# Re-mapping tokens to partitions for the attention load, the scratch round trip and the FFN row layout, with a re-timed attention schedule

A Trainium2 kernel in raw Bass, reviewed for correctness before it was run.

## The reference

~~~python
import numpy as np
import jax
import jax.numpy as jnp
def _softmax(x, axis=-1):
    return jax.nn.softmax(x, axis=axis)
def _gelu(x):
    return jax.nn.gelu(x, approximate=True)
def _silu(x):
    return jax.nn.silu(x)
def _sigmoid(x):
    return jax.nn.sigmoid(x)
def _layernorm(x, axis=-1, eps=1e-05):
    m = jnp.mean(x, axis=axis, keepdims=True)
    v = jnp.var(x, axis=axis, keepdims=True)
    return (x - m) / jnp.sqrt(v + eps)
def _scatter_add(tgt, idx, src, axis=0):
    return tgt.at[idx].add(src)
def _segment_sum(src, seg, n):
    return jax.ops.segment_sum(src, seg, n)
kernel_name = 'mk_sandwich_d1_jaxref_r4_70ec3f'
def setup_inputs(seed: int=0):
    np.random.seed(seed)
    _w = jnp.asarray
    def _L0_attn_setup():
        import jax, jax.numpy as jnp
        import numpy as np
        from jax import lax
        SPLIT = 8
        DIM = 16
        EPS = 1e-05
        def _branch(q, k, v, cw, cb, H_sp, W_sp, Hg, Wg):
            B, N, C = q.shape
            hd = C
            scale = hd ** (-0.5)
            wsz = H_sp * W_sp
            nh, nw = (Hg // H_sp, Wg // W_sp)
            def part(t):
                t = t.reshape(B, nh, H_sp, nw, W_sp, C).transpose(0, 1, 3, 2, 4, 5)
                return t.reshape(-1, wsz, 1, hd).transpose(0, 2, 1, 3)
            vimg = v.reshape(B, nh, H_sp, nw, W_sp, C).transpose(0, 1, 3, 5, 2, 4)
            vimg = vimg.reshape(-1, C, H_sp, W_sp)
            lepe = lax.conv_general_dilated(vimg, cw, (1, 1), [(1, 1), (1, 1)], dimension_numbers=('NCHW', 'OIHW', 'NCHW'), feature_group_count=C)
            lepe = lepe + cb[None, :, None, None]
            lepe = lepe.reshape(-1, 1, hd, wsz).transpose(0, 1, 3, 2)
            vw = vimg.reshape(-1, 1, hd, wsz).transpose(0, 1, 3, 2)
            attn = jax.nn.softmax(part(q) * scale @ jnp.swapaxes(part(k), -1, -2), axis=-1)
            out = attn @ vw + lepe
            out = out.transpose(0, 2, 1, 3).reshape(B, nh, nw, H_sp, W_sp, C)
            out = out.transpose(0, 1, 3, 2, 4, 5).reshape(B, N, C)
            return out
        key = jax.random.key(seed)
        ks = jax.random.split(key, 8)
        B, H, W = (8, 512, 512)
        d = DIM
        h = d // 2
        return {'x': jax.random.normal(ks[0], (B, H, W), jnp.float32), 'qkv_w': jax.random.normal(ks[1], (d, 3 * d), jnp.float32) * d ** (-0.5), 'conv_w0': jax.random.normal(ks[2], (h, 1, 3, 3), jnp.float32) * 0.3, 'conv_b0': jax.random.normal(ks[3], (h,), jnp.float32) * 0.02, 'conv_w1': jax.random.normal(ks[4], (h, 1, 3, 3), jnp.float32) * 0.3, 'conv_b1': jax.random.normal(ks[5], (h,), jnp.float32) * 0.02, 'proj_w': jax.random.normal(ks[6], (d, d), jnp.float32) * d ** (-0.5), 'proj_b': jax.random.normal(ks[7], (d,), jnp.float32) * 0.02, 'ln_w': jnp.ones((d,), jnp.float32), 'ln_b': jnp.zeros((d,), jnp.float32)}
    _L0_attn_in = _L0_attn_setup()
    def _L0_ffn_setup():
        import jax, jax.numpy as jnp
        import numpy as np
        HIDDEN = 512
        INTER = 2048
        B, S = (4, 256)
        def _qmatmul(x, w_int8, scale):
            y = jnp.einsum('bsh,ho->bso', x, w_int8.astype(x.dtype))
            return y * scale
        key = jax.random.key(seed)
        ks = jax.random.split(key, 7)
        x = jax.random.normal(ks[0], (B, S, HIDDEN), dtype=jnp.float32)
        w_gate = jax.random.randint(ks[1], (HIDDEN, INTER), -128, 128, dtype=jnp.int32).astype(jnp.int8)
        w_up = jax.random.randint(ks[2], (HIDDEN, INTER), -128, 128, dtype=jnp.int32).astype(jnp.int8)
        w_down = jax.random.randint(ks[3], (INTER, HIDDEN), -128, 128, dtype=jnp.int32).astype(jnp.int8)
        s_gate = jax.random.uniform(ks[4], (INTER,), dtype=jnp.float32) * 0.02 + 0.001
        s_up = jax.random.uniform(ks[5], (INTER,), dtype=jnp.float32) * 0.02 + 0.001
        s_down = jax.random.uniform(ks[6], (HIDDEN,), dtype=jnp.float32) * 0.02 + 0.001
        return {'x': x, 'w_gate': w_gate, 'w_up': w_up, 'w_down': w_down, 's_gate': s_gate, 's_up': s_up, 's_down': s_down}
    _L0_ffn_in = _L0_ffn_setup()
    _d = {'L0_attn_x': _L0_attn_in['x'], 'L0_attn_qkv_w': _L0_attn_in['qkv_w'], 'L0_attn_conv_w0': _L0_attn_in['conv_w0'], 'L0_attn_conv_b0': _L0_attn_in['conv_b0'], 'L0_attn_conv_w1': _L0_attn_in['conv_w1'], 'L0_attn_conv_b1': _L0_attn_in['conv_b1'], 'L0_attn_proj_w': _L0_attn_in['proj_w'], 'L0_attn_proj_b': _L0_attn_in['proj_b'], 'L0_attn_ln_w': _L0_attn_in['ln_w'], 'L0_attn_ln_b': _L0_attn_in['ln_b'], 'L0_ffn_w_gate': _L0_ffn_in['w_gate'], 'L0_ffn_w_up': _L0_ffn_in['w_up'], 'L0_ffn_w_down': _L0_ffn_in['w_down'], 'L0_ffn_s_gate': _L0_ffn_in['s_gate'], 'L0_ffn_s_up': _L0_ffn_in['s_up'], 'L0_ffn_s_down': _L0_ffn_in['s_down']}
    _x0 = _d['L0_attn_x']
    _d['L0_attn_x'] = jax.random.normal(jax.random.fold_in(jax.random.key(seed), 1), (4, 1024, 512), dtype=_x0.dtype)
    del _x0
    return _d
def reference(L0_attn_x, L0_attn_qkv_w, L0_attn_conv_w0, L0_attn_conv_b0, L0_attn_conv_w1, L0_attn_conv_b1, L0_attn_proj_w, L0_attn_proj_b, L0_attn_ln_w, L0_attn_ln_b, L0_ffn_w_gate, L0_ffn_w_up, L0_ffn_w_down, L0_ffn_s_gate, L0_ffn_s_up, L0_ffn_s_down):
    def _L0_attn_ref(x, qkv_w, conv_w0, conv_b0, conv_w1, conv_b1, proj_w, proj_b, ln_w, ln_b):
        import jax, jax.numpy as jnp
        import numpy as np
        from jax import lax
        SPLIT = 8
        DIM = 16
        EPS = 1e-05
        def _branch(q, k, v, cw, cb, H_sp, W_sp, Hg, Wg):
            B, N, C = q.shape
            hd = C
            scale = hd ** (-0.5)
            wsz = H_sp * W_sp
            nh, nw = (Hg // H_sp, Wg // W_sp)
            def part(t):
                t = t.reshape(B, nh, H_sp, nw, W_sp, C).transpose(0, 1, 3, 2, 4, 5)
                return t.reshape(-1, wsz, 1, hd).transpose(0, 2, 1, 3)
            vimg = v.reshape(B, nh, H_sp, nw, W_sp, C).transpose(0, 1, 3, 5, 2, 4)
            vimg = vimg.reshape(-1, C, H_sp, W_sp)
            lepe = lax.conv_general_dilated(vimg, cw, (1, 1), [(1, 1), (1, 1)], dimension_numbers=('NCHW', 'OIHW', 'NCHW'), feature_group_count=C)
            lepe = lepe + cb[None, :, None, None]
            lepe = lepe.reshape(-1, 1, hd, wsz).transpose(0, 1, 3, 2)
            vw = vimg.reshape(-1, 1, hd, wsz).transpose(0, 1, 3, 2)
            attn = jax.nn.softmax(part(q) * scale @ jnp.swapaxes(part(k), -1, -2), axis=-1)
            out = attn @ vw + lepe
            out = out.transpose(0, 2, 1, 3).reshape(B, nh, nw, H_sp, W_sp, C)
            out = out.transpose(0, 1, 3, 2, 4, 5).reshape(B, N, C)
            return out
        B, H, W = x.shape
        Hg, Wg = (H // 4, W // 4)
        C = DIM
        tok = x.reshape(B, H * W // C, C)
        qkv = (tok @ qkv_w).reshape(B, -1, 3, C)
        q, k, v = (qkv[:, :, 0], qkv[:, :, 1], qkv[:, :, 2])
        h = C // 2
        x1 = _branch(q[..., :h], k[..., :h], v[..., :h], conv_w0, conv_b0, 1, SPLIT, Hg, Wg)
        x2 = _branch(q[..., h:], k[..., h:], v[..., h:], conv_w1, conv_b1, SPLIT, 1, Hg, Wg)
        att = jnp.concatenate([x1, x2], axis=-1) @ proj_w + proj_b
        mu = att.mean(-1, keepdims=True)
        var = ((att - mu) ** 2).mean(-1, keepdims=True)
        normed = (att - mu) * lax.rsqrt(var + EPS) * ln_w + ln_b
        tok = tok + normed
        return jnp.transpose(tok, (0, 2, 1)).reshape(B, H, W)
    def _L0_ffn_ref(x, w_gate, w_up, w_down, s_gate, s_up, s_down):
        import jax, jax.numpy as jnp
        import numpy as np
        HIDDEN = 512
        INTER = 2048
        B, S = (4, 256)
        def _qmatmul(x, w_int8, scale):
            y = jnp.einsum('bsh,ho->bso', x, w_int8.astype(x.dtype))
            return y * scale
        gate = jax.nn.silu(_qmatmul(x, w_gate, s_gate))
        up = _qmatmul(x, w_up, s_up)
        fuse = gate * up
        return _qmatmul(fuse, w_down, s_down)
    x = L0_attn_x
    x = x + _layernorm(_L0_attn_ref(_layernorm(x, axis=-1), L0_attn_qkv_w, L0_attn_conv_w0, L0_attn_conv_b0, L0_attn_conv_w1, L0_attn_conv_b1, L0_attn_proj_w, L0_attn_proj_b, L0_attn_ln_w, L0_attn_ln_b), axis=-1)
    x = x + _layernorm(_L0_ffn_ref(_layernorm(x, axis=-1), L0_ffn_w_gate, L0_ffn_w_up, L0_ffn_w_down, L0_ffn_s_gate, L0_ffn_s_up, L0_ffn_s_down), axis=-1)
    return x
_drawn_inputs = setup_inputs
def setup_inputs(seed=0):
    import zlib
    import numpy as np
    out = dict(_drawn_inputs(seed))
    spreads = {'L0_attn_ln_w': (1.0, 0.2), 'L0_attn_ln_b': (0.0, 0.8)}
    factors = {'L0_attn_conv_b0': 5.989, 'L0_attn_conv_b1': 8.0, 'L0_attn_proj_b': 7.786}
    for name, (base, spread) in spreads.items():
        noise = np.random.default_rng([zlib.crc32(name.encode()), seed]).standard_normal(out[name].shape)
        drawn = base * np.exp(spread * noise) if base else spread * noise
        out[name] = jnp.asarray(drawn.astype(out[name].dtype))
    for name, factor in factors.items():
        out[name] = (out[name] * factor).astype(out[name].dtype)
    return out
~~~

## The kernel before

This version passed the check below.

Parts that the change does not touch are left out, as marked.

~~~python
from contextlib import ExitStack
import concourse.bass as bass
from concourse import mybir
P = 128
B, H, W = 4, 1024, 512
C = 16
HB = C // 2
WIN = 8
INTER = 2048
EPS = 1e-5
ROWS = 512
TILES = B * H // ROWS
NCH = ROWS // (4 * WIN)
EDGE = W // 2
SLICES = 2
NQ = ROWS // P
KB = W // P
MB = INTER // P
QKVL = 4 * P
XSCALE = 2.0 ** 10
SOFTMAX_SCALE = HB ** -0.5
F32 = mybir.dt.float32
F16 = mybir.dt.float16
I8 = mybir.dt.int8
I32 = mybir.dt.int32
ALU = mybir.AluOpType
ACT = mybir.ActivationFunctionType
AX = mybir.AxisListType
UNITS = 4
FIRST_CONSTS = 3
LATER = 9
CASTS = 3 * KB
SETUP_POOL = 5
LAG = 3
SPLITS = 4
ATT_LINKS = 19
def sandwich_kernel(nc, x, qkv_w, conv_w0, conv_b0, conv_w1, conv_b1, proj_w, proj_b, ln_w, ln_b,
                    w_gate, w_up, w_down, s_gate, s_up, s_down, scratch, out):
    with ExitStack() as ctx:
        def sb(name, shape, dt=F32):
            return ctx.enter_context(nc.sbuf_tensor(name, shape, dt))
        def pb(name, shape=(P, 512), dt=F32):
            return ctx.enter_context(nc.psum_tensor(name, list(shape), dt))
        def sem(name):
            return ctx.enter_context(nc.semaphore(name))
# ... lines 46 to 78 left out
        xl = sb("xl", [P, SLICES, WIN, P])
        prod = sb("prod", [P, 2, 4 * WIN * WIN * HB])
        sum4 = sb("sum4", [P, 2, 1024])
        probs = sb("probs", [P, 2, WIN, WIN, WIN])
        smax = sb("smax", [P, 2 * WIN * WIN])
        ssum = sb("ssum", [P, 2 * WIN * WIN])
        attn = sb("attn", [P, 2, WIN, WIN, HB])
        catt = sb("catt", [P, 2, 4, P])
        cent = sb("cent", [P, WIN, WIN, C])
        csq = catt[:].rearrange("p u h (t c) -> p (u h) t c", c=C)
        cvar = sb("cvar", [P, WIN * WIN])
        crs = sb("crs", [P, WIN * WIN])
        ratt = sb("ratt", [P, C, WIN, C])
        early = ratt[:].rearrange("p c h t -> p (c h t)")
        wsm = early[0:C, 0:3 * C]
        wvt = early[0:C, 3 * C:6 * C].rearrange("p (f c) -> p f c", f=3)
        filt = early[0:C, P:P + 2 * HB * 9].rearrange("p (b n) -> p b n", b=2)
        pws = early[0:C, 3 * P:3 * P + C]
        cbr = early[0:C, 4 * P:5 * P]
        spread = early[0:C, 5 * P:6 * P]
        tapped = early[:, 6 * P:7 * P].rearrange("p (s t c) -> p s t c", s=2, t=WIN)
        o1 = sb("o1", [P, NQ, W])
        xr = sb("xr", [P, NQ, W])
        x1 = sb("x1", [P, NQ, W])
        fst = sb("fst", [P, NQ, 6])
        fmv = sb("fmv", [P, 3, NQ, 2])
# ... lines 105 to 181 left out
        fhi_done = sem("fhi_done")
        flo_done = sem("flo_done")
        down_done = sem("down_done")
        y_chain = sem("y_chain")
        acc_read = sem("acc_read")
        y_stats = sem("y_stats")
        y_pool = sem("y_pool")
        y_rs = sem("y_rs")
        y_norm = sem("y_norm")
        y_sum = sem("y_sum")
        x1_done = sem("x1_done")
        s_out = sem("s_out")
        x_att = x.rearrange("b (s k h a) (e w) -> (b s) e a k h w", s=2, k=NCH, h=WIN, a=4, e=2)
        x_ffn = x.rearrange("b (hi lo s k g) n -> b s lo k hi (g n)", hi=HB, lo=2, s=2, g=2)
        out_ffn = out.rearrange("b (hi lo s k g) n -> b s lo k hi (g n)", hi=HB, lo=2, s=2, g=2)
        r_store = scratch.rearrange("t k c (h a e w) -> t e a k (c h) w", h=WIN, a=4, e=2)
        r_load = scratch.rearrange("t k (hi lo) n -> t (k hi) (lo n)", lo=2)
        def bank(i):
            return ps_q if i % 2 == 0 else ps_t
        def bank_read(i):
            return q_read if i % 2 == 0 else t_read
        def need(eng, s, value):
            if not (isinstance(value, int) and value <= 0):
                eng.wait_ge(s, value)
        def uses_of(step):
            if step[0] in ("xt_transpose", "cat_transpose"):
                return 1, 0
            if step[0] in ("proj", "ln1_fin"):
                return 0, 1
            if step[0] in ("qkv", "fx_transpose"):
                return (0, 1) if step[2] % 2 == 0 else (1, 0)
            return 0, 0
        def uses(steps):
            return [sum(uses_of(s)[i] for s in steps) for i in (0, 1)]
        def attention_steps(ahead):
            p, a, b, c = (1, 0), (1, 1), (2, 0), (2, 1)
            plan = [
                (2, ("qk", a, 0)), (3, ("cat_transpose", p, 0)), (4, ("cat_transpose", p, 1)), (5, ("ln1_stats", 2)),
                (6, ("proj", p, 0)), (7, ("proj", p, 1)), (7, ("qk", a, 1)), (8, ("ln1_fin", 2)),
                (9, ("square", p, 0)), (9, ("square", p, 1)), (10, ("qk", a, 2)), (11, ("cent_var", p)),
                (11, ("ln1_apply", 2, 0)), (12, ("cent_std", p)), (12, ("ln1_apply", 2, 1)), (12, ("qk", a, 3)),
                (13, ("cent_out", p)), (13, ("xt_transpose", b, 0)), (14, ("xt_transpose", b, 1)), (14, ("softmax", a)),
                (16, ("qkv", b, 0)), (16, ("exp", a)), (16, ("pv", a, 0)), (17, ("qkv", b, 1)),
                (17, ("qkv", b, 2)), (18, ("pv", a, 1)), (18, ("qkv", b, 3)), (19, ("qkv", b, 4)), (20, ("pv", a, 2)),
                (20, ("qkv", b, 5)), (21, ("pv", a, 3)), (21, ("qkv", b, 6)), (22, ("qkv", b, 7)),
                (23, ("token_bias", b)), (23, ("pv_sum", a, 2)), (23, ("pv_sum", a, 3)), (23, ("attn_out", a)),
                (24, ("load_xr", 1)),
                (25, ("qk", b, 0)), (25, ("cat_transpose", a, 0)), (26, ("cat_transpose", a, 1)), (26, ("qk", b, 1)),
                (27, ("proj", a, 0)), (28, ("proj", a, 1)), (28, ("qk", b, 2)),
                (29, ("square", a, 0)), (29, ("square", a, 1)), (29, ("cent_var", a)), (29, ("xt_transpose", c, 0)),
                (30, ("cent_std", a)), (30, ("xt_transpose", c, 1)), (30, ("qk", b, 3)), (31, ("cent_out", a)),
                (31, ("att_store", 1)), (32, ("qkv", c, 0)), (33, ("softmax", b)), (33, ("qkv", c, 1)),
                (34, ("qkv", c, 2)), (35, ("exp", b)), (35, ("pv", b, 0)), (35, ("qkv", c, 3)), (36, ("pv", b, 1)),
                (36, ("qkv", c, 4)), (37, ("qkv", c, 5)), (38, ("pv", b, 2)), (38, ("qkv", c, 6)),
                (39, ("qkv", c, 7)), (39, ("token_bias", c)), (39, ("load_xb", 3)), (40, ("ffn_norm1", 1)),
                (41, ("norm1_add", 1)), (42, ("ffn_norm2", 1)), (44, ("pv", b, 3)),
                (45, ("norm2_apply", 1))]
            return [(slot, s) for slot, s in plan if ahead or s[1] not in (2, 3, b, c)]
        def body_steps(first_half=True, ahead=True, before=True):
            plan = attention_steps(ahead) if first_half else []
            if not before:
                p = (1, 0)
                plan = [(0, ("pv", p, 2)), (1, ("pv", p, 3)), (2, ("pv_sum", p, 2)), (3, ("pv_sum", p, 3)),
                        (3, ("attn_out", p))] \
                    + [(max(slot, 5), step) for slot, step in plan]
            else:
                plan = [(0, ("attn_out", (1, 0)))] * first_half \
                    + [(1, ("finish", -1)), (8, ("finish_apply", -1)), (15, ("finish_add", -1, 0)),
                       (17, ("finish_add", -1, 1))] + plan
            plan.append((20, ("keep_x1", 0)))
# ... lines 252 to 268 left out
        START = [("load_xb", 0), ("ln1_stats", 0), ("blocks", 0), ("ln1_fin", 0), ("scales", 0), ("ln1_apply", 0, 0), ("ln1_apply", 0, 1)] \
# ... lines 270 to 279 left out
        BEFORE = [("qk", a, 0), ("cat_transpose", p, 0), ("cat_transpose", p, 1), ("ln1_stats", 1), ("proj", p, 0),
# ... lines 281 to 294 left out
        FIRST = body_steps(before=False)
        MIDDLE = body_steps()
# ... lines 297 to 315 left out
                used[:] = [before[i] + n[i] * (t - 1) for i in (0, 1)]
                run(MIDDLE, t)
            used[:] = [before[i] + n[i] * (TILES - 4) for i in (0, 1)]
            run(MIDDLE, TILES - 3)
            run(LAST2, TILES - 2)
            run(LAST1, TILES - 1)
        block = ctx.enter_context(nc.Block())
        @block.sync
        def _(sp):
            def load_xb(t, *_):
                need(sp, xt_tr, 4 * t)
                need(sp, xl_done, 4 * t)
                for e in range(2):
                    for a in range(4):
                        p0 = 64 * e + 16 * a
                        if isinstance(t, int):
                            src = x_att[t, e, a]
                        else:
                            src = x_att[bass.ds(t, 1), e, a].rearrange("o k h w -> (o k) h w")
                        sp.dma_start(xb[p0:p0 + NCH], src).then_inc(s_xb, 16)
            def load_xr(t, *_):
                need(sp, x1_done, t)
                if isinstance(t, int) and t == 0:
                    sp.wait_ge(w_cast, 2 * KB)
                for lo in range(2):
                    if isinstance(t, int):
                        src = x_ffn[t // 2, t % 2, lo]
                    else:
                        src = x_ffn[bass.ds(t // 2, 1), bass.ds(t % 2, 1), lo].rearrange("b s k hi n -> (b s k) hi n")
                    dst = xr[:, 2 * lo:2 * lo + 2, :].rearrange("p q n -> p (q n)")
                    sp.dma_start(dst, src).then_inc(s_xr, 16)
            def att_store(t, *_):
                if isinstance(t, int) and t == 0:
                    sp.wait_ge(w_cast, CASTS)
                need(sp, ratt_done, 2 * t + 2)
                for e in range(2):
                    for a in range(4):
                        p0 = 64 * e + 16 * a
                        if isinstance(t, int):
                            dst = r_store[t, e, a]
                        else:
                            dst = r_store[bass.ds(t, 1), e, a].rearrange("o k s w -> (o k) s w")
                        if (e, a) == (1, 0):
                            if isinstance(t, int) and t == 1:
                                sp.wait_ge(fx_tr, KB)
                            need(sp, s_out, 32 * (t - 1))
                        sp.dma_start(dst, ratt[p0:p0 + NCH].rearrange("p c h w -> p (c h) w")).then_inc(s_ratt, 16)
                sp.wait_ge(s_ratt, 128 * t + 128)
                src = r_load[t] if isinstance(t, int) else r_load[bass.ds(t, 1)].rearrange("o p n -> (o p) n")
                sp.dma_start(o1[:].rearrange("p q n -> p (q n)"), src).then_inc(s_o1, 16)
            def finish_add(t, lo, *_):
                sp.wait_ge(y_sum, NQ * t + 2 * lo + 2)
                if isinstance(t, int):
                    dst = out_ffn[t // 2, t % 2, lo]
                else:
                    dst = out_ffn[bass.ds(t // 2, 1), bass.ds(t % 2, 1), lo].rearrange("b s k hi n -> (b s k) hi n")
                sp.dma_start(dst, y[:, 2 * lo:2 * lo + 2, :].rearrange("p q n -> p (q n)")).then_inc(s_out, 16)
            load_xb(0)
            sp.wait_ge(s_const2, 16 * LATER)
            for staged, w, loaded in zip((x1, xr, o1), (w_gate, w_up, w_down), s_wload):
                rows = w.shape[0] // P
                sp.dma_start(staged[:].rearrange("p q n -> p (q n)").bitcast(I32).rearrange("p (k n) -> p k n", k=rows),
                             w.rearrange("(k p) n -> p k n", p=P)).then_inc(loaded, 16)
            def load_later(t, *_):
                if not (isinstance(t, int) and t == 0):
                    load_xb(t)
            walk(sp, {"load_xb": load_later, "load_xr": load_xr, "att_store": att_store, "finish_add": finish_add})
            sp.wait_ge(s_out, 32 * TILES)
            sp.wait_ge(s_ratt, 128 * TILES)
        @block.tensor
        def _(pe):
            def ln1_fin(t, ut, uq):
                if isinstance(t, int) and t == 0:
                    pe.wait_ge(blocks_done, 1)
                pe.wait_ge(ln1_stats, t + 1)
                need(pe, q_read, uq)
                nc.tensor.matmul(ps_q[:, 0:2 * WIN], pair[:], mv[:].rearrange("p h s -> p (h s)"),
                                 start=True, stop=True).then_inc(ln1_pair, 1)
            def xt_transpose(at, u, ut, uq):
                t, g = at
                pe.wait_ge(xn_done, 2 * t + u + 1)
# ... lines 397 to 399 left out
                mm.then_inc(xt_tr, 1)
            def qkv(at, h, ut, uq):
                need(pe, bank_read(h), uq if h % 2 == 0 else ut)
                if h == 0:
# ... lines 404 to 414 left out
            def cat_transpose(at, u, ut, uq):
# ... lines 416 to 420 left out
                mm.then_inc(cat_tr, 1)
            def proj(at, u, ut, uq):
                if isinstance(at[0], int) and at == (0, 0):
                    pe.wait_ge(scales_set, 1)
# ... lines 425 to 429 left out
            def fx_transpose(t, k, ut, uq):
                pe.wait_ge(fx_done, NQ * t + NQ)
                need(pe, bank_read(k), uq if k % 2 == 0 else ut)
                for q in range(NQ):
                    mm = nc.tensor.transpose(bank(k)[:, P * q:P * q + P], o1[:, q, P * k:P * k + P], ident[:])
                mm.then_inc(fx_tr, 1)
            def gate_or_up(ps, w, done):
                for k in range(KB):
# ... lines 438 to 464 left out
            def scales(t, ut, uq):
# ... lines 466 to 472 left out
                nc.tensor.matmul(ps_acc[2][:, 0:1], ones[:], top[0:1, 2:3], start=True, stop=True).then_inc(top_all, 1)
            pe.wait_ge(setup_pool, SETUP_POOL)
            todo = {"ln1_fin": ln1_fin, "xt_transpose": xt_transpose, "qkv": qkv, "cat_transpose": cat_transpose,
                    "proj": proj, "fx_transpose": fx_transpose, "gate": gate, "up": up, "down": down,
# ... lines 477 to 485 left out
        def _(act):
            def ln1_apply(t, u, ut, uq):
                if u == 0:
                    act.wait_ge(ln1_rs, t + 1)
# ... lines 490 to 492 left out
                a.then_inc(xn_done, 1)
            def xt_transpose(at, u, ut, uq):
                t, g = at
                act.wait_ge(xt_tr, 4 * t + 2 * g + u + 1)
                nc.scalar.activation(xt[:, 4 * u:4 * u + 4, :].rearrange("p h r -> p (h r)"), ps_t[:],
                                     ACT.Copy).then_inc(t_read, 1)
            def qkv(at, h, ut, uq):
                t, g = at
                act.wait_ge(qkv_done, WIN * (2 * t + g) + h + 1)
                if h == 0:
                    need(act, cat_tr, 2 * (2 * t + g) - 2)
                nc.scalar.activation(qkvl[:, g, h, :], bank(h)[:], ACT.Copy).then_inc(bank_read(h), 1)
            def exp(at, ut, uq):
                t, g = at
                act.wait_ge(sub_done, 2 * t + g + 1)
                pr = probs[:].rearrange("p b w i j -> p (b w i j)")
                nc.scalar.activation(pr, pr, ACT.Exp, scale=SOFTMAX_SCALE).then_inc(exp_done, 1)
            def cat_transpose(at, u, ut, uq):
# ... lines 511 to 513 left out
                nc.scalar.activation(catt[:, u].rearrange("p h r -> p (h r)"), ps_t[:], ACT.Copy).then_inc(t_read, 1)
            def square(at, u, ut, uq):
                act.wait_ge(q_read, uq)
                part = slice(4 * u, 4 * u + 4)
# ... lines 518 to 524 left out
            def fx_transpose(t, k, ut, uq):
                act.wait_ge(fx_tr, KB * t + k + 1)
                nc.scalar.activation(xhi[:, k, :], bank(k)[:], ACT.Copy).then_inc(xhi_done, 1)
            def cent_std(at, ut, uq):
                n = 2 * at[0] + at[1]
                act.wait_ge(cvar_done, n + 1)
                need(act, cn_done, n)
                nc.scalar.activation(crs[:], cvar[:], ACT.Sqrt, bias=epsc[:]).then_inc(crs_done, 1)
            def cast(t, i, ut, uq):
# ... lines 534 to 538 left out
                dst = (wg[:].rearrange("p k n -> p (k n)"), wu[:].rearrange("p k n -> p (k n)"),
                       wd[:].rearrange("p m n -> p (m n)"))[w]
                nc.scalar.activation(dst[:, part], staged[:, part], ACT.Copy).then_inc(w_cast, 1)
            def gate(t, m, ut, uq):
                if isinstance(t, int) and t == 0 and m == 0:
# ... lines 544 to 573 left out
            for dst, src in ((lnb, ln_b), (pbias, proj_b), (lnw, ln_w), (sdown, s_down)):
                n = src.shape[0]
                act.dma_start(dst[:], src.rearrange("(o n) -> o n", o=1).broadcast_to([P, n])).then_inc(s_const2, 16)
            for dst, src in ((sgate, s_gate), (sup, s_up)):
                act.dma_start(dst[:], src.rearrange("(m p) -> p m", p=P),
# ... lines 579 to 585 left out
        def _(pool):
            def inv_std(rs, nb, var, negmean, eps, chain, base, done):
                n = rs.shape[1]
                nc.gpsimd.tensor_tensor(rs, var, eps[:, 0:n], ALU.add).then_inc(chain, 1)
                pool.wait_ge(chain, base + 1)
                nc.gpsimd.tensor_tensor(rs, rs, neghalf[:, 0:n], ALU.pow).then_inc(chain, 1)
                pool.wait_ge(chain, base + 2)
                nc.gpsimd.tensor_tensor(nb, negmean, rs, ALU.mult).then_inc(done, 1)
            def ln1_fin(t, ut, uq):
                pool.wait_ge(ln1_var, t + 1)
                pool.wait_ge(q_read, uq + 1)
                inv_std(ln1[:, 2, :], ln1[:, 3, :], ln1[:, 0, :], ln1[:, 1, :], eps1, ln1_pool, 2 * t, ln1_rs)
            def token_bias(at, ut, uq):
                t, g = at
                pool.wait_ge(xn_done, 2 * t + 2)
                need(pool, ratt_done, 2 * t + g - 1)
                src = xb[:, :, P * g:P * g + P].rearrange("p h (t c) -> p h t c", c=C)
# ... lines 603 to 606 left out
            def halve(n, u, stage):
                pool.wait_ge(prod_done, 2 * UNITS * n + UNITS * stage + u + 1)
                return prod[:, u % 2, :], sum4[:, u % 2, :]
            def sum4_free(n, u, stage):
                links = [2, 4, 6, 8, 12, 14, 16, 18]
                i = UNITS * stage + u - 2
                need(pool, att_chain, ATT_LINKS * n + links[i] if i >= 0 else ATT_LINKS * (n - 1) + links[i])
            def qk(at, u, ut, uq):
                t, g = at
                n = 2 * t + g
# ... lines 617 to 619 left out
                nc.gpsimd.tensor_tensor(dst.rearrange("p (s c) -> p s c", c=4), s[:, :, 0:4], s[:, :, 4:8],
                                        ALU.add).then_inc(half_done, 1)
            def pv(at, u, ut, uq):
                t, g = at
                n = 2 * t + g
# ... lines 625 to 629 left out
            def attn_add(at, ut, uq):
                t, g = at
                pool.wait_ge(att_chain, ATT_LINKS * (2 * t + g) + 19)
                cat = qkvl[:, g, :, 3 * P:4 * P].rearrange("p h (t c) -> p h t c", c=C)
                nc.gpsimd.tensor_tensor(cat[:, :, :, 0:HB], cat[:, :, :, 0:HB], attn[:, 0], ALU.add)
                cat1 = cat[:, :, :, HB:C].rearrange("p h t c -> p t h c")
                nc.gpsimd.tensor_tensor(cat1, cat1, attn[:, 1], ALU.add).then_inc(cat_done, 1)
            def cent_out(at, ut, uq):
                t, g = at
                n = 2 * t + g
                pool.wait_ge(cn_done, n + 1)
                nc.gpsimd.tensor_tensor(cent[:].rearrange("p h t c -> p (h t) c"),
                                        cent[:].rearrange("p h t c -> p (h t) c"),
                                        lnw[:, None, :].broadcast_to([P, WIN * WIN, C]), ALU.mult).then_inc(lnw_chain, 1)
                pool.wait_ge(lnw_chain, n + 1)
                pool.wait_ge(xl_done, 2 * n + 2)
                if g == 0:
                    need(pool, s_ratt, 128 * t)
                nc.gpsimd.tensor_tensor(ratt[:, :, :, WIN * g:WIN * g + WIN].rearrange("p c h t -> p h t c"),
                                        cent[:], xl[:, g].rearrange("p h (t c) -> p h t c", c=C),
                                        ALU.add).then_inc(ratt_done, 1)
            def ffn_norm1(t, ut, uq):
                pool.wait_ge(f_stats, 2 * t + 1)
                need(pool, x1_done, t)
                inv_std(frs[:, 0, 0, :], frs[:, 0, 1, :], fmv[:, 0, :, 1], fmv[:, 0, :, 0], eps1, f_pool, 4 * t, f_rs)
            def ffn_norm2(t, ut, uq):
                pool.wait_ge(f_stats, 2 * t + 2)
                inv_std(frs[:, 1, 0, :], frs[:, 1, 1, :], fmv[:, 1, :, 1], fmv[:, 1, :, 0], epsx, f_pool, 4 * t + 2,
                        f_rs)
            def finish(t, ut, uq):
                pool.wait_ge(y_stats, t + 1)
                inv_std(frs[:, 2, 0, :], frs[:, 2, 1, :], fmv[:, 2, :, 1], fmv[:, 2, :, 0], eps1, y_pool, 2 * t, y_rs)
            def finish_add(t, u, ut, uq):
                pool.wait_ge(x1_done, t + 1)
                for q in range(2 * u, 2 * u + 2):
                    pool.wait_ge(y_norm, NQ * t + q + 1)
                    nc.gpsimd.tensor_tensor(y[:, q, :], y[:, q, :], x1[:, q, :], ALU.add).then_inc(y_sum, 1)
            def fuse_lo(t, m, ut, uq):
                pool.wait_ge(fhi_done, MB * t + m + 1)
                need(pool, down_done, MB * t + m + 1 - SPLITS)
                nc.gpsimd.tensor_tensor(flo[:, m % SPLITS, :], fuse[:, m % 2, :], fhi[:, m % SPLITS, :],
                                        ALU.subtract).then_inc(flo_done, 1)
            for const, value in ((ident, 0.0), (pair, 0.0), (spread, 0.0), (tokens, 1.0), (neghalf, -0.5), (eps1, EPS),
                                 (epsx, EPS * XSCALE ** -2), (epsc, EPS * C)):
                nc.gpsimd.memset(const[:], value).then_inc(pool_zero, 1)
            pool.wait_ge(pool_zero, 8)
            nc.gpsimd.affine_select(out=ident[:], in_=ident[:], compare_op=ALU.not_equal, fill=1.0, base=0,
                                    pattern=[[-1, P]], channel_multiplier=1).then_inc(setup_pool, 1)
            spread3 = spread.rearrange("p (t c) -> p t c", c=C)
            nc.gpsimd.affine_select(out=spread3, in_=spread3, compare_op=ALU.not_equal, fill=1.0, base=0,
                                    pattern=[[0, WIN], [-1, C]], channel_multiplier=1).then_inc(setup_pool, 1)
            nc.gpsimd.affine_select(out=tokens[:], in_=tokens[:], compare_op=ALU.is_ge, fill=0.0, base=C,
                                    pattern=[[-C, WIN + 2]], channel_multiplier=1).then_inc(pool_zero, 1)
            pool.wait_ge(pool_zero, 9)
            nc.gpsimd.affine_select(out=tokens[:], in_=tokens[:], compare_op=ALU.is_ge, fill=0.0, base=-1,
                                    pattern=[[C, WIN + 2]], channel_multiplier=-1).then_inc(tokens_done, 1)
            for i, off in enumerate((0, 64, -64)):
                if i:
                    pool.wait_ge(setup_pool, 2 + i)
                nc.gpsimd.affine_select(out=pair[:], in_=pair[:], compare_op=ALU.not_equal, fill=0.5, base=off,
                                        pattern=[[-1, P]], channel_multiplier=1).then_inc(setup_pool, 1)
            def token_bias_first(at, ut, uq):
                if isinstance(at[0], int) and at == (0, 0):
                    pool.wait_ge(s_const2, 16 * LATER)
                token_bias(at, ut, uq)
            def cent_out_first(at, ut, uq):
                if isinstance(at[0], int) and at == (0, 0):
                    pool.wait_ge(lnw_done, 1)
                cent_out(at, ut, uq)
            walk(pool, {"ln1_fin": ln1_fin, "token_bias": token_bias_first, "qk": qk, "pv": pv, "attn_out": attn_add,
                        "cent_out": cent_out_first, "ffn_norm1": ffn_norm1,
                        "ffn_norm2": ffn_norm2, "finish": finish, "finish_add": finish_add, "fuse_lo": fuse_lo})
        @block.vector
        def _(dve):
            def mean_var(st, n, mean, var, chain, base, done, sign, scale=1.0):
                dve.wait_ge(chain, base + 1)
                nc.vector.tensor_tensor(mean, st[:, :, 1], st[:, :, 4], ALU.add)
                nc.vector.tensor_tensor(st[:, :, 0], st[:, :, 1], st[:, :, 4], ALU.subtract)
                nc.vector.tensor_tensor(st[:, :, 3], st[:, :, 2], st[:, :, 5], ALU.add).then_inc(chain, 1)
                dve.wait_ge(chain, base + 2)
                nc.vector.tensor_scalar(mean, mean, 0.5 * sign, None, ALU.mult)
                nc.vector.scalar_tensor_tensor(st[:, :, 0], st[:, :, 0], 0.25 * scale, st[:, :, 0], ALU.mult,
                                               ALU.mult).then_inc(chain, 1)
                dve.wait_ge(chain, base + 3)
                nc.vector.scalar_tensor_tensor(var, st[:, :, 3], scale / n, st[:, :, 0], ALU.mult,
                                               ALU.add).then_inc(done, 1)
            def ln1_stats_(t, ut, uq):
                dve.wait_ge(s_xb, 128 * t + 128)
                for h in range(WIN):
                    a = nc.vector.bn_stats(bst[:, h, :], xb[:, h, :])
# ... lines 720 to 733 left out
            def products(at, u, stage, left, right):
# ... lines 735 to 741 left out
                a.then_inc(prod_done, 1)
            def reduce_unit(at, u, stage, dst):
                t, g = at
                n = 2 * t + g
# ... lines 746 to 750 left out
                else:
                    a = sum4[:, u % 2, :].rearrange("p (w jc) -> p w jc", jc=4 * HB)
                    lo, hi, one, two = a[:, :, 0:2 * HB], a[:, :, 2 * HB:], a[:, :, 0:HB], a[:, :, HB:2 * HB]
                nc.vector.tensor_tensor(lo, lo, hi, ALU.add).then_inc(att_chain, 1)
                dve.wait_ge(att_chain, link)
                nc.vector.tensor_tensor(dst, one, two, ALU.add).then_inc(att_chain, 1)
            def scores_at(u):
                return probs[:, u // 2, 4 * (u % 2):4 * (u % 2) + 4].rearrange("p w i j -> p (w i j)")
            def attn_at(u):
                return attn[:, u // 2, 4 * (u % 2):4 * (u % 2) + 4].rearrange("p w i c -> p (w i) c")
            def qk(at, u, ut, uq):
                t, g = at
                if u == 0 or u == 1 and isinstance(t, int) and at == (0, 0):
# ... lines 764 to 767 left out
                products(at, u, 0,
                         lambda g, br, w: window(g, 0, br, w)[:, :, None, :].broadcast_to([P, WIN, WIN, HB]),
                         lambda g, br, w: window(g, 1, br, w)[:, None, :, :].broadcast_to([P, WIN, WIN, HB]))
            def softmax(at, ut, uq):
                t, g = at
                n = 2 * t + g
# ... lines 774 to 779 left out
                nc.vector.tensor_tensor(pr, pr, smax[:, :, None].broadcast_to([P, 2 * WIN * WIN, WIN]),
                                        ALU.subtract).then_inc(sub_done, 1)
            def pv(at, u, ut, uq):
                t, g = at
                n = 2 * t + g
# ... lines 785 to 793 left out
                if u == 1:
# ... lines 795 to 797 left out
                    nc.vector.reciprocal(ssum[:], ssum[:])
            def pv_sum(at, u, ut, uq):
                reduce_unit(at, u, 1, attn_at(u))
            def attn_out(at, ut, uq):
                t, g = at
                n = 2 * t + g
                dve.wait_ge(att_chain, ATT_LINKS * n + 18)
                o = attn[:].rearrange("p b w i c -> p (b w i) c")
                nc.vector.tensor_tensor(o, o, ssum[:, :, None].broadcast_to([P, 2 * WIN * WIN, HB]),
                                        ALU.mult).then_inc(att_chain, 1)
            def proj(at, u, ut, uq):
                t, g = at
                dve.wait_ge(proj_done, 2 * (2 * t + g) + u + 1)
                need(dve, ratt_done, 2 * t + g)
                nc.vector.tensor_tensor(cent[:, 4 * u:4 * u + 4].rearrange("p h t c -> p (h t) c"),
                                        ps_q[:].rearrange("p (s c) -> p s c", c=C),
                                        bproj[:, None, :].broadcast_to([P, 4 * WIN, C]), ALU.add).then_inc(q_read, 1)
            def cent_var(at, ut, uq):
                t, g = at
                dve.wait_ge(sq_done, 2 * (2 * t + g) + 2)
                nc.vector.tensor_reduce(cvar[:], csq.rearrange("p h t c -> p (h t) c"), AX.X,
                                        ALU.add).then_inc(cvar_done, 1)
            def cent_out(at, ut, uq):
                t, g = at
                dve.wait_ge(crs_done, 2 * t + g + 1)
                nc.vector.reciprocal(crs[:], crs[:]).then_inc(crs_chain, 1)
                dve.wait_ge(crs_chain, 2 * t + g + 1)
                c = cent[:].rearrange("p h t c -> p (h t) c")
                nc.vector.tensor_tensor(c, c, crs[:, :, None].broadcast_to([P, WIN * WIN, C]),
                                        ALU.mult).then_inc(cn_done, 1)
            def row_stats(src, i, st, chain, base, done, scale=1.0):
                for q in range(NQ):
                    a = nc.vector.bn_stats(st[:, q, :], src[:, q, :])
                a.then_inc(chain, 1)
                mean_var(st, W, fmv[:, i, :, 0], fmv[:, i, :, 1], chain, base, done, -1.0, scale)
            def ffn_norm1(t, ut, uq):
                dve.wait_ge(s_o1, 16 * (t + 1))
                row_stats(o1, 0, fst, f_chain, 6 * t, f_stats)
            def norm1_add(t, ut, uq):
                dve.wait_ge(f_rs, 2 * t + 1)
                dve.wait_ge(s_xr, 32 * t + 32)
                for q in range(NQ):
                    nc.vector.scalar_tensor_tensor(xr[:, q, :], o1[:, q, :], frs[:, 0, 0, q:q + 1], xr[:, q, :],
                                                   ALU.mult, ALU.add).then_inc(xr_sum, 1)
            def ffn_norm2(t, ut, uq):
                dve.wait_ge(xr_sum, NQ * t + NQ)
                row_stats(xr, 1, fst, f_chain, 6 * t + 3, f_stats, XSCALE ** -2)
            def fx_transpose(t, k, ut, uq):
                dve.wait_ge(xhi_done, KB * t + k + 1)
                nc.vector.tensor_tensor(xlo[:, k, :], bank(k)[:], xhi[:, k, :],
                                        ALU.subtract).then_inc(bank_read(k), 1)
# ... lines 849 to 854 left out
            def finish(t, ut, uq):
                dve.wait_ge(down_done, MB * t + MB)
                if not (isinstance(t, int) and t == TILES - 1):
                    dve.wait_ge(fx_tr, KB * (t + 2))
                else:
                    dve.wait_ge(s_out, 32 * t)
                for q in range(NQ):
                    nc.vector.tensor_tensor(y[:, q, :], ps_acc[q][:], sdown[:], ALU.mult).then_inc(acc_read, 1)
                dve.wait_ge(acc_read, NQ * t + NQ)
                row_stats(y, 2, yst, y_chain, 3 * t, y_stats)
            nc.vector.memset(ones[:], 1.0).then_inc(wvt_done, 1)
# ... lines 866 to 871 left out
            for br in range(2):
                f = filt[:, br, :].rearrange("p (c f) -> p f c", f=9)
                part = slice(HB * br, HB * br + HB)
                nc.vector.tensor_tensor(wvt[:, :, part],
                                        wsm[:, None, 2 * C + HB * br:2 * C + HB * br + HB].broadcast_to([C, 3, HB]),
                                        f[:, 3:6, :] if br == 0 else f[:, 1:8:3, :], ALU.mult).then_inc(wvt_done, 1)
            def blocks(t, ut, uq):
                dve.wait_ge(rows_spread, 1)
                dve.wait_ge(tokens_done, 1)
                rows = ps_acc[0][:, 0:6 * C].rearrange("p (f c) -> p f c", c=C)
                def marked(dst, f, chans, s):
                    n = chans.stop - chans.start
                    return nc.vector.tensor_tensor(dst, rows[:, f, None, chans].broadcast_to([P, WIN, n]),
# ... lines 885 to 932 left out
_INS = ["L0_attn_x", "L0_attn_qkv_w", "L0_attn_conv_w0", "L0_attn_conv_b0", "L0_attn_conv_w1", "L0_attn_conv_b1",
        "L0_attn_proj_w", "L0_attn_proj_b", "L0_attn_ln_w", "L0_attn_ln_b", "L0_ffn_w_gate", "L0_ffn_w_up",
        "L0_ffn_w_down", "L0_ffn_s_gate", "L0_ffn_s_up", "L0_ffn_s_down"]
def kernel(**inputs):
    import numpy as _np
    import concourse.bacc as _bacc
    from concourse import mybir as _mybir
    from concourse.bass_utils import run_bass_kernel_spmd as _run
    nc = _bacc.Bacc("TRN2", target_bir_lowering=False, num_devices=1)
    arrays, args = {}, []
    for name in _INS:
        a = _np.ascontiguousarray(inputs[name])
        if a.dtype == _np.int8:
            a = a.view(_np.int32)
        arrays[f"in_{name}"] = a
        args.append(nc.dram_tensor(f"in_{name}", a.shape, _mybir.dt.from_np(a.dtype), kind="ExternalInput").ap())
    scratch = nc.dram_tensor("attn_rows", (TILES, NCH, C, 2 * W), F32, kind="Internal").ap()
    out = nc.dram_tensor("out_x", (B, H, W), F32, kind="ExternalOutput").ap()
    sandwich_kernel(nc, *args, scratch, out)
    r = _run(nc, [arrays], core_ids=[0])
    return r.results[0]["out_x"]
~~~

## The change

The partition order of the attention half becomes chunk-major, `(k a e)`. The eight strided stores of `ratt` through DRAM then collapse into one store covering all 128 partitions, and the reload becomes two half loads into `o1`. The input load is split by window row `h`, and `x_ffn`, `out_ffn`, `pair`, `ratt` and the scratch tensor are re-laid to match. Several attention steps also move by a few slots, so that ScalarE, GpSimd and VectorE wait less on each other. The tail body with `ahead` false runs the FFN norms two slots later.

~~~diff
--- before.py
+++ after.py
@@ -29,9 +29,9 @@
 UNITS = 4
 FIRST_CONSTS = 3
 LATER = 9
 CASTS = 3 * KB
-SETUP_POOL = 5
+SETUP_POOL = 4
 LAG = 3
 SPLITS = 4
 ATT_LINKS = 19
 def sandwich_kernel(nc, x, qkv_w, conv_w0, conv_b0, conv_w1, conv_b1, proj_w, proj_b, ln_w, ln_b,
@@ -87,10 +87,10 @@
         cent = sb("cent", [P, WIN, WIN, C])
         csq = catt[:].rearrange("p u h (t c) -> p (u h) t c", c=C)
         cvar = sb("cvar", [P, WIN * WIN])
         crs = sb("crs", [P, WIN * WIN])
-        ratt = sb("ratt", [P, C, WIN, C])
-        early = ratt[:].rearrange("p c h t -> p (c h t)")
+        ratt = sb("ratt", [P, WIN, C, C])
+        early = ratt[:].rearrange("p h c t -> p (h c t)")
         wsm = early[0:C, 0:3 * C]
         wvt = early[0:C, 3 * C:6 * C].rearrange("p (f c) -> p f c", f=3)
         filt = early[0:C, P:P + 2 * HB * 9].rearrange("p (b n) -> p b n", b=2)
         pws = early[0:C, 3 * P:3 * P + C]
@@ -190,13 +190,13 @@
         y_norm = sem("y_norm")
         y_sum = sem("y_sum")
         x1_done = sem("x1_done")
         s_out = sem("s_out")
-        x_att = x.rearrange("b (s k h a) (e w) -> (b s) e a k h w", s=2, k=NCH, h=WIN, a=4, e=2)
-        x_ffn = x.rearrange("b (hi lo s k g) n -> b s lo k hi (g n)", hi=HB, lo=2, s=2, g=2)
-        out_ffn = out.rearrange("b (hi lo s k g) n -> b s lo k hi (g n)", hi=HB, lo=2, s=2, g=2)
-        r_store = scratch.rearrange("t k c (h a e w) -> t e a k (c h) w", h=WIN, a=4, e=2)
-        r_load = scratch.rearrange("t k (hi lo) n -> t (k hi) (lo n)", lo=2)
+        x_att = x.rearrange("b (s k h a) (e w) -> (b s) h k (a e) w", s=2, k=NCH, h=WIN, a=4, e=2)
+        x_ffn = x.rearrange("b (hi lo s k g) n -> b s hi lo k (g n)", hi=2, lo=HB, s=2, g=2)
+        out_ffn = out.rearrange("b (hi lo s k g) n -> b s hi lo k (g n)", hi=2, lo=HB, s=2, g=2)
+        r_store = scratch.rearrange("t h (c k) (p w) -> t (k p) (h c) w", c=C, w=C)
+        r_load = scratch.rearrange("t h (hi r) n -> t hi r h n", hi=2)
         def bank(i):
             return ps_q if i % 2 == 0 else ps_t
         def bank_read(i):
             return q_read if i % 2 == 0 else t_read
@@ -217,26 +217,28 @@
             p, a, b, c = (1, 0), (1, 1), (2, 0), (2, 1)
             plan = [
                 (2, ("qk", a, 0)), (3, ("cat_transpose", p, 0)), (4, ("cat_transpose", p, 1)), (5, ("ln1_stats", 2)),
                 (6, ("proj", p, 0)), (7, ("proj", p, 1)), (7, ("qk", a, 1)), (8, ("ln1_fin", 2)),
-                (9, ("square", p, 0)), (9, ("square", p, 1)), (10, ("qk", a, 2)), (11, ("cent_var", p)),
-                (11, ("ln1_apply", 2, 0)), (12, ("cent_std", p)), (12, ("ln1_apply", 2, 1)), (12, ("qk", a, 3)),
-                (13, ("cent_out", p)), (13, ("xt_transpose", b, 0)), (14, ("xt_transpose", b, 1)), (14, ("softmax", a)),
-                (16, ("qkv", b, 0)), (16, ("exp", a)), (16, ("pv", a, 0)), (17, ("qkv", b, 1)),
+                (9, ("square", p, 0)), (9, ("square", p, 1)), (10, ("qk", a, 2)), (10, ("ln1_apply", 2, 0)),
+                (11, ("cent_var", p)), (11, ("ln1_apply", 2, 1)), (12, ("cent_std", p)), (12, ("qk", a, 3)),
+                (13, ("cent_out", p)), (14, ("xt_transpose", b, 0)), (15, ("xt_transpose", b, 1)), (14, ("softmax", a)),
+                (15, ("exp", a)), (16, ("qkv", b, 0)), (16, ("pv", a, 0)), (17, ("qkv", b, 1)),
                 (17, ("qkv", b, 2)), (18, ("pv", a, 1)), (18, ("qkv", b, 3)), (19, ("qkv", b, 4)), (20, ("pv", a, 2)),
                 (20, ("qkv", b, 5)), (21, ("pv", a, 3)), (21, ("qkv", b, 6)), (22, ("qkv", b, 7)),
-                (23, ("token_bias", b)), (23, ("pv_sum", a, 2)), (23, ("pv_sum", a, 3)), (23, ("attn_out", a)),
+                (23, ("pv_sum", a, 2)), (23, ("pv_sum", a, 3)), (23, ("attn_out", a)),
                 (24, ("load_xr", 1)),
                 (25, ("qk", b, 0)), (25, ("cat_transpose", a, 0)), (26, ("cat_transpose", a, 1)), (26, ("qk", b, 1)),
-                (27, ("proj", a, 0)), (28, ("proj", a, 1)), (28, ("qk", b, 2)),
+                (27, ("qk", b, 2)), (27, ("proj", a, 0)), (27, ("token_bias", b)), (28, ("proj", a, 1)),
                 (29, ("square", a, 0)), (29, ("square", a, 1)), (29, ("cent_var", a)), (29, ("xt_transpose", c, 0)),
                 (30, ("cent_std", a)), (30, ("xt_transpose", c, 1)), (30, ("qk", b, 3)), (31, ("cent_out", a)),
                 (31, ("att_store", 1)), (32, ("qkv", c, 0)), (33, ("softmax", b)), (33, ("qkv", c, 1)),
                 (34, ("qkv", c, 2)), (35, ("exp", b)), (35, ("pv", b, 0)), (35, ("qkv", c, 3)), (36, ("pv", b, 1)),
                 (36, ("qkv", c, 4)), (37, ("qkv", c, 5)), (38, ("pv", b, 2)), (38, ("qkv", c, 6)),
                 (39, ("qkv", c, 7)), (39, ("token_bias", c)), (39, ("load_xb", 3)), (40, ("ffn_norm1", 1)),
                 (41, ("norm1_add", 1)), (42, ("ffn_norm2", 1)), (44, ("pv", b, 3)),
                 (45, ("norm2_apply", 1))]
+            if not ahead:
+                plan = [(slot + 2 if slot >= 40 else slot, s) for slot, s in plan]
             return [(slot, s) for slot, s in plan if ahead or s[1] not in (2, 3, b, c)]
         def body_steps(first_half=True, ahead=True, before=True):
             plan = attention_steps(ahead) if first_half else []
             if not before:
@@ -324,53 +326,44 @@
         def _(sp):
             def load_xb(t, *_):
                 need(sp, xt_tr, 4 * t)
                 need(sp, xl_done, 4 * t)
-                for e in range(2):
-                    for a in range(4):
-                        p0 = 64 * e + 16 * a
-                        if isinstance(t, int):
-                            src = x_att[t, e, a]
-                        else:
-                            src = x_att[bass.ds(t, 1), e, a].rearrange("o k h w -> (o k) h w")
-                        sp.dma_start(xb[p0:p0 + NCH], src).then_inc(s_xb, 16)
+                for h in range(WIN):
+                    src = x_att[t, h] if isinstance(t, int) else x_att[bass.ds(t, 1), h].rearrange("o k p w -> (o k) p w")
+                    sp.dma_start(xb[:, h, :], src).then_inc(s_xb, 16)
             def load_xr(t, *_):
                 need(sp, x1_done, t)
                 if isinstance(t, int) and t == 0:
                     sp.wait_ge(w_cast, 2 * KB)
-                for lo in range(2):
+                for hi in range(2):
                     if isinstance(t, int):
-                        src = x_ffn[t // 2, t % 2, lo]
+                        src = x_ffn[t // 2, t % 2, hi]
                     else:
-                        src = x_ffn[bass.ds(t // 2, 1), bass.ds(t % 2, 1), lo].rearrange("b s k hi n -> (b s k) hi n")
-                    dst = xr[:, 2 * lo:2 * lo + 2, :].rearrange("p q n -> p (q n)")
+                        src = x_ffn[bass.ds(t // 2, 1), bass.ds(t % 2, 1), hi].rearrange("b s lo k n -> (b s lo) k n")
+                    dst = xr[:, 2 * hi:2 * hi + 2, :].rearrange("p q n -> p (q n)")
                     sp.dma_start(dst, src).then_inc(s_xr, 16)
             def att_store(t, *_):
                 if isinstance(t, int) and t == 0:
                     sp.wait_ge(w_cast, CASTS)
+                need(sp, s_out, 32 * (t - 1))
                 need(sp, ratt_done, 2 * t + 2)
-                for e in range(2):
-                    for a in range(4):
-                        p0 = 64 * e + 16 * a
-                        if isinstance(t, int):
-                            dst = r_store[t, e, a]
-                        else:
-                            dst = r_store[bass.ds(t, 1), e, a].rearrange("o k s w -> (o k) s w")
-                        if (e, a) == (1, 0):
-                            if isinstance(t, int) and t == 1:
-                                sp.wait_ge(fx_tr, KB)
-                            need(sp, s_out, 32 * (t - 1))
-                        sp.dma_start(dst, ratt[p0:p0 + NCH].rearrange("p c h w -> p (c h) w")).then_inc(s_ratt, 16)
-                sp.wait_ge(s_ratt, 128 * t + 128)
-                src = r_load[t] if isinstance(t, int) else r_load[bass.ds(t, 1)].rearrange("o p n -> (o p) n")
-                sp.dma_start(o1[:].rearrange("p q n -> p (q n)"), src).then_inc(s_o1, 16)
-            def finish_add(t, lo, *_):
-                sp.wait_ge(y_sum, NQ * t + 2 * lo + 2)
+                dst = r_store[t] if isinstance(t, int) else r_store[bass.ds(t, 1)].rearrange("o p s w -> (o p) s w")
+                sp.dma_start(dst, ratt[:].rearrange("p h c w -> p (h c) w")).then_inc(s_ratt, 16)
+                for hi in range(2):
+                    if hi == 0:
+                        sp.wait_ge(s_ratt, 16 * t + 16)
+                    elif isinstance(t, int) and t == 1:
+                        sp.wait_ge(fx_tr, KB)
+                    src = r_load[t, hi] if isinstance(t, int) else r_load[bass.ds(t, 1), hi].rearrange("o r h n -> (o r) h n")
+                    dst = o1[:, 2 * hi:2 * hi + 2, :].rearrange("p g (h n) -> p (g h) n", n=P)
+                    sp.dma_start(dst, src).then_inc(s_o1, 16)
+            def finish_add(t, hi, *_):
+                sp.wait_ge(y_sum, NQ * t + 2 * hi + 2)
                 if isinstance(t, int):
-                    dst = out_ffn[t // 2, t % 2, lo]
+                    dst = out_ffn[t // 2, t % 2, hi]
                 else:
-                    dst = out_ffn[bass.ds(t // 2, 1), bass.ds(t % 2, 1), lo].rearrange("b s k hi n -> (b s k) hi n")
-                sp.dma_start(dst, y[:, 2 * lo:2 * lo + 2, :].rearrange("p q n -> p (q n)")).then_inc(s_out, 16)
+                    dst = out_ffn[bass.ds(t // 2, 1), bass.ds(t % 2, 1), hi].rearrange("b s lo k n -> (b s lo) k n")
+                sp.dma_start(dst, y[:, 2 * hi:2 * hi + 2, :].rearrange("p q n -> p (q n)")).then_inc(s_out, 16)
             load_xb(0)
             sp.wait_ge(s_const2, 16 * LATER)
             for staged, w, loaded in zip((x1, xr, o1), (w_gate, w_up, w_down), s_wload):
                 rows = w.shape[0] // P
@@ -380,9 +373,9 @@
                 if not (isinstance(t, int) and t == 0):
                     load_xb(t)
             walk(sp, {"load_xb": load_later, "load_xr": load_xr, "att_store": att_store, "finish_add": finish_add})
             sp.wait_ge(s_out, 32 * TILES)
-            sp.wait_ge(s_ratt, 128 * TILES)
+            sp.wait_ge(s_ratt, 16 * TILES)
         @block.tensor
         def _(pe):
             def ln1_fin(t, ut, uq):
                 if isinstance(t, int) and t == 0:
@@ -643,10 +636,10 @@
                                         lnw[:, None, :].broadcast_to([P, WIN * WIN, C]), ALU.mult).then_inc(lnw_chain, 1)
                 pool.wait_ge(lnw_chain, n + 1)
                 pool.wait_ge(xl_done, 2 * n + 2)
                 if g == 0:
-                    need(pool, s_ratt, 128 * t)
-                nc.gpsimd.tensor_tensor(ratt[:, :, :, WIN * g:WIN * g + WIN].rearrange("p c h t -> p h t c"),
+                    need(pool, s_ratt, 16 * t)
+                nc.gpsimd.tensor_tensor(ratt[:, :, :, WIN * g:WIN * g + WIN].rearrange("p h c t -> p h t c"),
                                         cent[:], xl[:, g].rearrange("p h (t c) -> p h t c", c=C),
                                         ALU.add).then_inc(ratt_done, 1)
             def ffn_norm1(t, ut, uq):
                 pool.wait_ge(f_stats, 2 * t + 1)
@@ -682,13 +675,14 @@
                                     pattern=[[-C, WIN + 2]], channel_multiplier=1).then_inc(pool_zero, 1)
             pool.wait_ge(pool_zero, 9)
             nc.gpsimd.affine_select(out=tokens[:], in_=tokens[:], compare_op=ALU.is_ge, fill=0.0, base=-1,
                                     pattern=[[C, WIN + 2]], channel_multiplier=-1).then_inc(tokens_done, 1)
-            for i, off in enumerate((0, 64, -64)):
-                if i:
-                    pool.wait_ge(setup_pool, 2 + i)
-                nc.gpsimd.affine_select(out=pair[:], in_=pair[:], compare_op=ALU.not_equal, fill=0.5, base=off,
-                                        pattern=[[-1, P]], channel_multiplier=1).then_inc(setup_pool, 1)
+            pair3 = pair[:].rearrange("p (r e) -> p r e", e=2)
+            for e in range(2):
+                if e:
+                    pool.wait_ge(setup_pool, 3)
+                nc.gpsimd.affine_select(out=pair3, in_=pair3, compare_op=ALU.not_equal, fill=0.5, base=-e,
+                                        pattern=[[-2, P // 2], [0, 2]], channel_multiplier=1).then_inc(setup_pool, 1)
             def token_bias_first(at, ut, uq):
                 if isinstance(at[0], int) and at == (0, 0):
                     pool.wait_ge(s_const2, 16 * LATER)
                 token_bias(at, ut, uq)
@@ -830,9 +824,9 @@
                     a = nc.vector.bn_stats(st[:, q, :], src[:, q, :])
                 a.then_inc(chain, 1)
                 mean_var(st, W, fmv[:, i, :, 0], fmv[:, i, :, 1], chain, base, done, -1.0, scale)
             def ffn_norm1(t, ut, uq):
-                dve.wait_ge(s_o1, 16 * (t + 1))
+                dve.wait_ge(s_o1, 32 * (t + 1))
                 row_stats(o1, 0, fst, f_chain, 6 * t, f_stats)
             def norm1_add(t, ut, uq):
                 dve.wait_ge(f_rs, 2 * t + 1)
                 dve.wait_ge(s_xr, 32 * t + 32)
@@ -945,9 +939,9 @@
         if a.dtype == _np.int8:
             a = a.view(_np.int32)
         arrays[f"in_{name}"] = a
         args.append(nc.dram_tensor(f"in_{name}", a.shape, _mybir.dt.from_np(a.dtype), kind="ExternalInput").ap())
-    scratch = nc.dram_tensor("attn_rows", (TILES, NCH, C, 2 * W), F32, kind="Internal").ap()
+    scratch = nc.dram_tensor("attn_rows", (TILES, WIN, C * NCH, P), F32, kind="Internal").ap()
     out = nc.dram_tensor("out_x", (B, H, W), F32, kind="ExternalOutput").ap()
     sandwich_kernel(nc, *args, scratch, out)
     r = _run(nc, [arrays], core_ids=[0])
     return r.results[0]["out_x"]
~~~

## The check

The check is the build for the chip, then a run in the instruction-level simulator with its race detector on. The run must end, and the outputs must be finite and agree with the reference within bounds. The ways it can end:

A. it passes
B. a data race: two accesses to the same memory (SBUF, PSUM or DRAM) that nothing orders, a PSUM bank conflict among them
C. a semaphore race: a wait that different increments can meet, or an increment or clear that is not ordered with a wait and can change what the wait sees
D. deadlock or hang: instructions wait on each other for ever, whether the build finds the cycle, the simulator stops, or the run times out
E. NaN or inf turns up in an output or on the way
F. wrong values: finite, but they differ from the reference by more than the check allows
G. a read of memory that was never written or still holds another tile's data, or an access out of bounds
H. the build refuses the kernel: no space, an operand or instruction that the hardware rules do not allow, or a check of the builder such as low-precision accumulation
I. the chip stops the program with an error

## The review, before the run

**Layout.** `x_att` now gives p = 8k + 2a + e. The merge `(a e)` is legal because a has stride 512 and e has stride 256. `ratt[p,h,c,tok]` lands at `scratch[t, h, 16c+k, 16(2a+e)+tok]`. In `r_store`, `(k p)` merges as 128 = 8·16 and `(h c)` merges as 32768 = 16·2048.

`r_load[t, hi]` puts row r = 16·lo + k at columns (h, n). `o1` receives these as g = h//4 and column 128·(h%4) + n. `x_ffn` and `out_ffn` use channel c = 8·hi + lo, partition 16·lo + k and q = 2·hi + g, so `o1`, `xr` and `y` agree. The store fills 128·128·16 = 262144 words, which is the whole tile of scratch, so no unwritten bytes are read.

The DMA shapes `[16,8,256]` against `[128,256]` differ in form. The old `load_xr` did the same with `[16,8,1024]` against `[128,1024]`.

**pair.** The two halves of an x row now sit at p and p^1. The value tested is p − 2r − e over `[[-2, 64],[0, 2]]`, which writes 0.5 exactly where p//2 == m//2. `setup_pool` counts ident, spread and two selects, so 4 = `SETUP_POOL`. The second select waits for 3.

**Semaphore counts.**
- `s_xb`: 8 DMAs × 16 = 128 per tile, as `ln1_stats_` expects.
- `s_ratt`: 16 per tile. SP waits 16t+16, `cent_out` waits 16t, and the end waits 16·TILES.
- `s_o1`: two loads, 32 per tile, and `ffn_norm1` waits 32(t+1).
- `s_xr` and `s_out` stay at 32 per tile.

All DMA waits are on full totals, as the Trainium skill's DMA page demands.

**Least trusted place: reuse of `o1` in `att_store`.** At t = 1, `s_out` needs 0 and is skipped. `sp.wait_ge(fx_tr, KB)` guards only hi = 1, so the hi = 0 load has no direct wait on tile 0's transposes, which read all four q of `o1`.

The order still exists through `need(sp, ratt_done, 4)`. That count needs `cent_out` of (1,1), whose `proj` sits at slots 27 and 28. In walk order this follows `fx_transpose(0,*)`, because gate 0 needs all of its output. ACT waits `fx_tr`, DVE waits `xhi_done`, and DVE later raises `cn_done`. Pool waits on that and raises `ratt_done`, and SP waits on `ratt_done`. The missing direct wait is therefore covered.

For t ≥ 2 the `s_out` wait now precedes the store and both loads. It needs the outputs of tile t−2, whose `finish_add` is at slots 15 and 17 of the same body, before `att_store` at 31. SP cannot block itself there.

**Other reuse.**
- `ratt`: rewritten only after `s_ratt` reaches 16t. The setup views in `early` keep their offsets, and `cent_out` with g = 0 writes the same address set as before.
- Scratch: read only after the store's semaphore.
- `xl`: `token_bias(b)` at slot 27 still follows `cent_out(p)` at 13 and waits `ratt_done`. It precedes `load_xb` at 39.

**Schedule moves.** Every moved step still follows its producers. `ln1_apply` follows `ln1_fin` at 8. `xt_transpose` follows `ln1_apply`. `exp` at 15 follows `softmax` at 14. `qk(b,2)` follows `attn_out(a)`, so the `att_chain` order per unit is unchanged. Each body keeps the same number of bank uses, and `uses` recomputes positions from the walk.

The plan was already unsorted, since `keep_x1` at slot 20 is appended last, so 14/15/14 is harmless. The tail's `norm2_apply` moves from 45 to 47. That fits if the hidden merge has 48 slots (gate, up and down over MB = 16), but the merge code is not shown.

**Build.** The store has 16384 runs of 64 bytes in one DMA, about 1024 per engine. That is far below the 65,535 per engine given in the skill's DMA page. A stricter builder limit is a small residual risk.

**Numerics.** The arithmetic is unchanged.

A 0.80, B 0.06, C 0.02, D 0.03, E 0.01, F 0.03, G 0.01, H 0.04, I 0.00.

Forecast: A

## The result

The version passed the check.

## Which parts matter

Each of these was run through the same check:

- the change without its part at lines 239 to 335 (from `return [(slot, s) for slot, s in plan if ahead or s[1] not in (2, 3, b`) of the kernel before: was refused by the build ("AssertionError: in_.size() = 2048, out.size() = 32768 in_.shape = (8, 256), out.shape = (16, 8, 256) /   line 948, in kernel: sandwich_kernel(nc, *args, scratch, out) /   line 323, in sandwich_kernel: @block.sync")
- the change without its part at lines 340 to 372 (from `for lo in range(2):`) of the kernel before: was refused by the build ("AssertionError: in_.size() = 32768, out.size() = 16 in_.shape = (16, 128, 16), out.shape = (16,) /   line 379, in _: walk(sp, {"load_xb": load_later, "load_xr": load_xr, "att_store": att_store, "finish_add": finish_add}) /   line 314, in walk: run(BEFORE, 0)")
- the change without its part at lines 686 to 949 (from `for i, off in enumerate((0, 64, -64)):`) of the kernel before: failed with a data race ("RaceCondition: Single-core race (core 0) / READ(pair) without proper synchronization with prior op WRITE(pair) which is Pool instruction #20, but this READ is only synchronized with Pool instructions through #19. / Prior Instruction I-4601 :  PL TensorScalarAffineSelect out=[dt.float32@pair_set:[[128, 128], [1, 128]]] in=[R[Pool_val_1056964608_4602], dt.float32@pair_set:[[128, 128], [1, 128]]] base=-64 pattern=[[-1, 128]] channel_multiplier=1 compare_op=AluOpType.not_equal fill_value=nan  update:S[setup_pool]++1")

## Why

**The token map.** `x_att` puts the half rows at p = 8k + 2a + e. `ratt[p, h, c, tok]` goes to scratch row 16c + k, column 16(2a + e) + tok. `r_load[t, hi]` reads r = 16·lo + k, and `dst = o1[:, 2 * hi:2 * hi + 2, :].rearrange("p g (h n) -> p (g h) n", n=P)` places it at q = 2hi + h//4, column 128·(h%4) + n.

In the reference, channel c and grid row 128s + 8k + h fall in output row 64c + 32s + 2k + h//4. With c = 8hi + lo, that is the row that `(hi lo s k g)` names in `x_ffn` and `out_ffn`. The residual and the output therefore agree with `o1`.

**The parts depend on each other.** Keeping the old loads against the new `x_att` was refused: 2048 elements against 32768. Keeping the old stores was refused because `r_store[t, e, a]` had shrunk to shape (16,). Both messages compare sizes.

The third run kept the old scratch shape and still built. By count, `(TILES, NCH, C, 2 * W)` under the new patterns gives 64·256·16 elements, the same 262144 as `ratt`. An equal-sized wrong layout can thus get past the build; what values it gives was not run.

**`pair`.** The two selects write 0.5 where p = 2r + e, which is p//2 == m//2. The increments of `setup_pool` are `ident`, `spread` and two selects, so 4 matches `pe.wait_ge(setup_pool, SETUP_POOL)`. With the old three selects left in, there are five increments against a wait for 4. The detector then reported the read of `pair` unordered with the select of `base=-64`, the last of `(0, 64, -64)`.

That run also kept `16 * (t + 1)` on `s_o1`. Two loads now raise that semaphore, so 16 could be met with a half of `o1` still in flight. That slip alone was not run.

**Reuse of `o1`.** For t ≥ 2, `need(sp, s_out, 32 * (t - 1))` stands before the store and both loads. It needs the output of tile t−2, whose `finish` first did `dve.wait_ge(fx_tr, KB * (t + 2))`. With t−2 put in, that is KB·t, so every transpose through tile t−1 has read `o1`.

SP issues that output at slots 15 and 17, ahead of `att_store` at 31, so SP does not wait on work it has yet to issue.

For t = 1 the `s_out` wait is skipped, and `sp.wait_ge(fx_tr, KB)` stands only before the hi = 1 load. The hi = 0 load appears to rest on `need(sp, ratt_done, 2 * t + 2)`. Pool raises that after `cn_done` from DVE. DVE's `fx_transpose` waited for `xhi_done`, which ACT raised after `fx_tr`. This path needs DVE's tile-0 `fx_transpose` steps to precede `cent_out` of (1,1) in program order. The step lists and the walk that fix this are in left-out lines; the clean run agrees with them but does not isolate them. Moving or dropping the `fx_tr` wait was not run.

**`ratt`.** One store per tile makes 16, and SP, Pool and the final wait all use 16 per tile. A final wait left at `128 * TILES` would never be met (not run).

**Not settled.** No run isolates the slot moves, the two-slot delay of the FFN norms in the body with `ahead` false, or the earlier `s_out` wait. The margin to the numeric bound is not shown.

## On a chip

No chip run is shown. The Trainium skill's page "DMA: Bandwidth & Descriptors" supports the waits on full semaphore totals and puts roughly 1024 descriptors per engine, by count from the code, far below the 65,535 limit; it also says runs below 512 B miss line rate, so the 64-byte runs of the store leave its speed open. How closely the chip's `Exp` and `Sqrt` tables keep the numeric margin is also open, by the page "ScalarE: Activation LUTs".

## The review in hindsight

The forecast was right. Two steps decided it. One carried (p, h, c, tok) through scratch into `o1` and matched it with `x_ffn`. The other counted increments, "so 4 = `SETUP_POOL`". The run with the old selects confirms that this count mattered, since it raced on `pair`.

The review also picked the right place to distrust, the hi = 0 load at t = 1, and found an order through `ratt_done`.

One gap is real. For t ≥ 2 it wrote "SP cannot block itself there", which closes deadlock only. It did not say what protects tile t−1's transposes of `o1` from the next load, though `att_store` has no `fx_tr` wait on those trips. The line `dve.wait_ge(fx_tr, KB * (t + 2))` in `finish`, reached through `s_out`, closes it.

Its remark that DMA shapes may "differ in form" is borne out: the build's refusals compare sizes.

## What to carry to other kernels

When a change re-maps data between partitions, follow one element by formula through every rearrange. The build refused transfers of unequal size here but accepted an old scratch shape of equal size. When the number of DMAs or setup instructions on a semaphore changes, recount every wait on it: one select more than the constant `SETUP_POOL` counted was enough for a race. Where several transfers are in flight together on one semaphore, a wait that relies on any of them must stand at their full total, as the Trainium skill's page "DMA: Bandwidth & Descriptors" explains.
